# A change to a kernel

A Trainium2 kernel in raw Bass. Each change is traced through the code before it is run; then its result is given, and at the end why.

## The inputs

From the reference program:

~~~python
kernel_name = 'mk_prb_d1_jaxref_r4_2e98cc'
~~~

The reference program's inputs, by name, type and shape:

~~~text
L0_attn_x: float32 [4, 1024, 256]
L0_attn_Wq: float32 [256, 256]
L0_attn_bq: float32 [256]
L0_attn_Wk: float32 [256, 256]
L0_attn_bk: float32 [256]
L0_attn_Wv: float32 [256, 256]
L0_attn_bv: float32 [256]
L0_ffn_Wg: float32 [16, 256]
L0_ffn_We_gate: float32 [16, 128, 256]
L0_ffn_We_up: float32 [16, 128, 256]
L0_ffn_We_down: float32 [16, 256, 128]
L0_ffn_Ws_gate: float32 [512, 256]
L0_ffn_Ws_up: float32 [512, 256]
L0_ffn_Ws_down: float32 [256, 512]
L0_ffn_Wsg: float32 [1, 256]
~~~

## The kernel

This version passes the check below. Parts that the changes do not touch are left out, as marked.

~~~python
from contextlib import ExitStack
import numpy as np
import concourse.bass as bass
from concourse import mybir
F32 = mybir.dt.float32
F32R = mybir.dt.float32r
BF16 = mybir.dt.bfloat16
F16 = mybir.dt.float16
I32 = mybir.dt.int32
U32 = mybir.dt.uint32
ALU = mybir.AluOpType
ACT = mybir.ActivationFunctionType
X = mybir.AxisListType.X
P = 128
NB, NT, D = 4, 1024, 256
TILES = NB * NT // P
BT = NT // P
KD = D // P
NE, HID = 16, 128
SH = 512
SJ = SH // P
TOPK = 2
CT = 4
CHUNK = CT * P
NCH = TILES // CT
BLOCKS = TOPK * TILES + NE
PAIRS = BLOCKS // 2
RC = NE + 2
EPS = 1e-5
XR = 4
BANK = 512
MAPPED = 4
MAPS = TILES // MAPPED
MIDDLE = TILES * P // 2
HI, LO = 0, 1
PASSES = ((HI, HI), (HI, LO), (LO, HI))
def shape_constants():
# ... lines 38 to 40 left out
    before = [(e[:, None] == col[None, :] % NE) & (P // NE * c + j[:, None] < col[None, :] // NE)
              for c in range(TILES * NE // P)]
# ... lines 43 to 48 left out
    f = np.concatenate([
        np.eye(P, dtype=np.float32),
        np.tile(np.arange(NE, dtype=np.float32), (P, 1)),
        np.tile((np.arange(NE)[None, :] <= np.arange(NE)[:, None]).reshape(-1).astype(np.float32), (P, 1)),
        np.tile(np.arange(P, dtype=np.float32), (P, 1)),
# ... lines 54 to 56 left out
ORDER = [*range(4), *range(12, NE), *range(4, 12)]
AWAY = range(2, 6)
QT = TILES // 4
PER = P // NE
ROOTS = ((0,), (1,), (2, 3), (4, 5, 6, 7))
def plan():
    steps, held, unsplit, unmapped = [], [], list(range(NE)), list(range(-1, MAPS + 1))
    known = {"slots": False, "blocks": False}
    def hidden_held():
        while held:
            steps.append(("hidden", *held.pop(0)))
# ... lines 68 to 85 left out
    def up(c, j):
        steps.append(("gate_up", c, j))
        held.append((c, j))
        if j >= 2 or (c, j) == (0, 1):
            hidden_held()
        expert_next(c)
    def down(c, m):
        steps.append(("down", c, m))
        if m == 1:
            hidden_held()
# ... lines 96 to 101 left out
    def shared_next():
        part, c, n = shared.pop(0)
        part(c, n)
    def map_next():
        g = unmapped.pop(0)
        if 0 < g:
            steps.append(("rows_map", g - 1))
        if g + 1 < MAPS:
            steps.append(("slot_hots", g + 1))
        if not unmapped:
            steps.append(("rows_known",))
    def normed_root(*chunks):
        steps.append(("root", *chunks))
        steps.append(("invert", *chunks))
# ... lines 116 to 121 left out
    normed_root(2, 3)
    steps += [("norm", 2), ("logits", 0), ("shared_weights", 4), ("shared_weights", 5)]
    shared_next()
    for c in range(2, NCH + 1):
        if c < NCH:
            steps.append(("tokens_in", c))
        if c < 4:
# ... lines 129 to 131 left out
        if c + 1 < NCH:
            steps.append(("norm", c + 1))
        shared_next()
        steps.append(("logits", c - 1))
        if c % 2 == 0:
            steps.append(("best_experts", c // 2 - 1))
        if c == NCH:
            steps.append(("chosen",))
        shared_next()
    steps += [("counts",), ("expert_load", 0), ("expert_load", 1)]
    shared_next()
    steps += [("ranks",), ("slot_sums",)]
# ... lines 144 to 147 left out
        shared_next()
        if n % 2 == 0:
            map_next()
    steps += [("experts_of_blocks",), ("pair_scores",)]
    known["blocks"] = True
    while shared:
        shared_next()
# ... lines 155 to 176 left out
        if b in beside:
            steps.append(beside[b])
    beside = {1: ("values", 0), 3: ("values", 1), 5: ("heads", 0), 7: ("heads", 1)}
    steps += [("keys_load", 1), ("heads", 0, 0), ("values", 0, 0), ("gather", 0), ("gather", 1)]
    for n in range(TILES + 2):
        b, t = n // BT + 1, n % BT
        if 0 < n <= TILES:
            steps.append(("probs", n - 1))
        if n < TILES:
# ... lines 186 to 188 left out
            if b < NB and t in beside:
                kind, u = beside[t]
                steps.append((kind, b, u))
            if 1 < b < NB and t == 0:
                steps.append(("keys_load", b))
        if n > 1:
            steps += [("weigh", n - 2), ("finish", n - 2)]
            if n < TILES:
                steps.append(("gather", n))
    return steps
class Places:
    def __init__(self, steps):
        self.nth, seen = {}, {}
        for step in steps:
            seen[step[0]] = self.nth[step] = seen.get(step[0], 0) + 1
        self.before, in_bank = {}, {}
        ring, turn, summed = 0, 0, False
        for step in steps:
            kind = step[0]
            banks = []
            if kind == "tokens_in":
                banks = [(("turn", (turn + k) % 2), (*step, k)) for k in range(KD)]
                turn += KD
            elif kind == "rows_map":
                banks = [(("turn", turn % 2), step)]
                turn += 1
            elif kind in ("blk_turn", "mix"):
# ... lines 216 to 231 left out
    def natural(w):
        return w.reshape(-1, P, w.shape[1]).transpose(1, 0, 2)
    def turned(w):
        return w.T.reshape(-1, P, w.shape[0]).transpose(1, 0, 2)
    router = np.concatenate([Wg, Wsg, np.zeros((RC - NE - 1, D), Wg.dtype)])
# ... lines 237 to 246 left out
def build(nc, x, bv, Wqkv, bqk_in, Wr, We, Ws, const_f, const_b, out):
    steps = plan()
    places = Places(steps)
    nth, before = places.nth, places.before
    ctx = ExitStack()
    with ctx:
        top = [(nc.sbuf_base + 63) // 64 * 64]
        def region(nbytes):
            at = top[0]
            top[0] += (nbytes + 31) // 32 * 32
            assert top[0] <= nc.sbuf_usable_end, top[0]
            return at
        def at(name, off, shape, dt=F32):
            return nc.alloc_sbuf_tensor_at(name, shape, dt, offset=off)
        def own(name, shape, dt=F32):
            size = 4 if dt in (F32, F32R, I32, U32) else 2
            return at(name, region(size * int(np.prod(shape[1:]))), shape, dt)
        acc = own("acc", [P, TILES, D])
        EWC = 3 * D
        PART = 4 * KD * NT
        r_ew = region(4 * NE * 2 * EWC)
# ... lines 268 to 271 left out
        XTC = 4 * 2 * KD * CHUNK
# ... lines 273 to 278 left out
        def place_of(expert):
            return r_ew + expert * 2 * EWC * 4
        xT_room = [at(f"xT{c}", r_xt + c * XTC, [P, 2, KD, CHUNK], F32R) for c in range(2)]
        xT_away = [at(f"xT{c}", place_of(4) + n * XTC, [P, 2, KD, CHUNK], F32R) for n, c in enumerate(AWAY)]
        xn = [at("xn0", r_xn, [P, CT, D]), at("xn1", place_of(4) + len(AWAY) * XTC, [P, CT, D])]
        logits_sb = at("logits_sb", place_of(12), [P, TILES, RC])
        shift_w = at("shift_w", place_of(11) + 2048, [P, KD, D])
        router_f = at("router_f", place_of(11) + 5120, [P, KD, RC])
        places16 = at("places16", place_of(11) + 5376, [P, P], F16)
        bq_wide = at("bq_wide", place_of(11) + 2048 + 4 * KD * D, [P, KD, P])
# ... lines 289 to 295 left out
        place_hot = at("place_hot", place_of(10), [P, 2, MAPPED * TOPK, P], F16)
        block_hot = at("block_hot", place_of(10) + 2 * 2 * MAPPED * TOPK * P,
                       [P, 2, MAPPED * TOPK, BLOCKS], F16)
        blk_x = at("blk_x", r_xn, [P, XR, 2, D])
        blk_xT = at("blk_xT", r_xt, [P, 2, 2, 2 * KD * P], F32R)
        blk_sil = at("blk_sil", r_h, [P, 2, 2, HID])
        blk_h = at("blk_h", r_h + 2048, [P, 2, 2, HID])
        blk_hT = at("blk_hT", r_h + 4096, [P, 2, 2, 2 * P], F32R)
        blk_y = at("blk_y", r_h + 8192, [P, XR, 2, D])
        w_mix, w_v = (at(n, r_w + i * 4 * 2 * KD * D, [P, 2, KD, D], F32R) for i, n in enumerate(("w_mix", "w_v")))
        wqk = at("wqk", r_w + 4 * 4 * KD * D, [P, 2, 2, KD, D], F32R)
        xbT = [[at("xbT_hi", r_w + 4 * 4 * KD * D, [P, KD, NT], F32R),
                at("xbT_lo", r_xt + 4 * 2 * 2 * 2 * KD * P, [P, KD, NT], F32R)],
               [at("xbT_hi1", r_ew + 2 * PART, [P, KD, NT], F32R), at("xbT_lo1", r_ew + 3 * PART, [P, KD, NT], F32R)]]
        r_xr = r_w + 4 * 4 * KD * D + PART
        qT = at("qT", r_ew, [P, 2, KD, NT], F32R)
        vv = at("vv", r_ew + 6 * PART, [P, 2, 2, BT, D], F32R)
# ... lines 313 to 317 left out
        ident = cf[:, 0:P]
        iota_e = cf[:, P:P + NE]
        tri_e = cf[:, P + NE:P + NE + NE * NE]
        iota_p = cf[:, P + NE + NE * NE:P + NE + NE * NE + P]
        iota_b = iota_p[:, 0:BLOCKS]
        token = cf[:, P + NE + NE * NE + P:P + NE + NE * NE + P + TILES]
        cb = own("cb", [P, P + 2 + NE], BF16)
        earlier = cb[:, 0:P]
        ones = cb[:, P:P + 1]
        same_e = cb[:, P + 2:P + 2 + NE]
        CB = P + 2 + NE
        router = own("router", [P, 2, KD, RC], F32R)
        sil = own("sil", [P, 2, BANK])
        moments = own("moments", [P, TILES, 2])
        bn_stats_out = own("bn_stats_out", [P, TILES, 6])
# ... lines 333 to 338 left out
        rstd = own("rstd", [P, TILES])
# ... lines 340 to 342 left out
        slotf = own("slotf", [P, TOPK, TILES])
        slot = own("slot", [P, TOPK, TILES], U32)
        slot_i = own("slot_i", [P, 2, TOPK, TILES], I32)
        slot_blk = own("slot_blk", [P, TOPK, TILES])
        slot_place = own("slot_place", [P, TILES, TOPK], F16)
# ... lines 348 to 365 left out
        ps = ctx.enter_context(nc.psum_tensor("ps", [P, 8, BANK], F32))
        rows = nc.dram_tensor("rows", (TILES * P, D), F32, kind="Internal").ap()
        rows_t = rows.rearrange("(i p) d -> p i d", p=P)
        keys = nc.dram_tensor("keys", (NCH, P, 2, KD, CHUNK), F32, kind="Internal").ap()
        ytab = nc.dram_tensor("ytab", (BLOCKS * P, D), F32, kind="Internal").ap()
        x_t = x.rearrange("(i p) d -> p i d", p=P)
        out_t = out.rearrange("(i p) d -> p i d", p=P)
        SCALE = float(D) ** -0.5
        def sem(name):
            return ctx.enter_context(nc.semaphore(name))
        ident_loaded, router_loaded, const_f_loaded = sem("ident_loaded"), sem("router_loaded"), sem("const_f_loaded")
# ... lines 377 to 379 left out
        expert_loaded = [sem(f"expert_loaded{n}") for n in range(2)]
        qkv_loaded = [sem(f"qkv_loaded{n}") for n in range(3)]
        keys_stored = [sem(f"keys_stored{c}") for c in range(NCH)]
        keys_loaded = [sem(f"keys_loaded{r}") for r in range(2)]
        blk_loaded = [sem(f"blk_loaded{n}") for n in range(XR)]
        zero_made = sem("zero_made")
        rows_stored = [sem(f"rows_stored{n}") for n in range(2)]
        y_stored = [sem(f"y_stored{n}") for n in range(XR)]
        gathered = [sem(f"gathered{n}") for n in range(2)]
        out_stored = sem("out_stored")
        stats, moments_made, var_made, root_made, inverted = (
            sem(n) for n in ("stats", "moments_made", "var_made", "root_made", "inverted"))
        normed_p, normed_a = sem("normed_p"), sem("normed_a")
        router_hi, router_lo = sem("router_hi"), sem("router_lo")
        turned, logits_made, logits_copied = sem("turned"), sem("logits_made"), sem("logits_copied")
        tops, top_index, tanh_made, scored = sem("tops"), sem("top_index"), sem("tanh_made"), sem("scored")
        routed, routed_pe = sem("routed"), sem("routed_pe")
        slot_parted, place_hot_made, block_hot_made, rows_mapped, rows_summed = (
            sem(n) for n in ("slot_parted", "place_hot_made", "block_hot_made", "rows_mapped", "rows_summed"))
        shared_hi, shared_lo, expert_hi, expert_lo = (
            sem(n) for n in ("shared_hi", "shared_lo", "expert_hi", "expert_lo"))
        xT_hi, xT_lo = sem("xT_hi"), sem("xT_lo")
# ... lines 402 to 407 left out
        shift_loaded, bq_widened, shift_summed, shift_made, shifted = (
            sem(n) for n in ("shift_loaded", "bq_widened", "shift_summed", "shift_made", "shifted"))
# ... lines 410 to 412 left out
        projected, head_hi, head_lo, v_projected, v_biased, v_hi, v_lo = (
            sem(n) for n in ("projected", "head_hi", "head_lo", "v_projected", "v_biased", "v_hi", "v_lo"))
        scores_made, max_made, exp_made, probs_turned, pT_hi, pT_lo, sum_inverted, weighed, z_added, moe_added = (
            sem(n) for n in ("scores_made", "max_made", "exp_made", "probs_turned", "pT_hi", "pT_lo", "sum_inverted",
                             "weighed", "z_added", "moe_added"))
        TURNS = KD * NCH
        ROUTED = {"ek": 2, "gap": 3, "hot": 6, "totals": 7, "summed": 14, "slots": 19, "blocks": 22}
        Y_LAST = 16 * (PAIRS // XR)
        ROWS_LAST = 16 * (NCH // 2)
        def inverse_of(c):
            return 5 * [c in group for group in ROOTS].index(True) + 4
        def xT_of(c):
            return xT_away[c - AWAY[0]] if c in AWAY else xT_room[c % 2]
        def chunks_of(chunks):
            return slice(CT * chunks[0], CT * chunks[-1] + CT)
        def down_bank(c, m):
            return 6 + before[("down", c, m)][0]
        def sync_program(e):
            def load_x(c):
                e.dma_start(acc[:, CT * c:CT * c + CT, :], x_t[:, CT * c:CT * c + CT, :]).then_inc(x_loaded[c], 16)
            def load_shared(n):
                cols = slice(n * KD * SH, (n + 1) * KD * SH)
                e.dma_start(stage_s[:, cols], Ws[:, cols]).then_inc(shared_loaded[n], 16)
            def load_expert(n):
                e.dma_start(stage_e[:, n % 2, :], We[ORDER[n]]).then_inc(expert_loaded[n % 2], 16)
# ... lines 438 to 451 left out
            for kind, *a in steps:
                if kind == "expert_load":
                    load_expert(a[0])
                elif kind == "norm":
                    c = a[0]
                    e.wait_ge(normed_p, CT // 2 * (c + 1))
                    e.wait_ge(normed_a, CT // 2 * (c + 1))
                    e.dma_start(rows_t[:, CT * c:CT * c + CT, :], xn[c % 2][:, :, :]).then_inc(rows_stored[c % 2], 16)
                elif kind == "logits":
# ... lines 461 to 471 left out
                elif kind == "blk_down":
                    b, y = a[0], a[0] % XR
                    e.wait_ge(y_copied_a if b % 2 else y_copied_v, b // 2 + 1)
                    e.dma_start(ytab[b * 2 * P:(b + 1) * 2 * P, :].rearrange("(n p) d -> p n d", p=P),
                                blk_y[:, y, :, :]).then_inc(y_stored[y], 16)
                elif kind == "keys_load":
                    b, r = a[0], a[0] % 2
                    if b == 0:
                        e.wait_ge(mixed, KD)
                        e.wait_ge(up, SJ * NCH)
                        for s in keys_stored:
                            e.wait_ge(s, 16)
                    elif b == 1:
                        e.wait_ge(blk_downed, 2 * PAIRS)
                    else:
                        e.wait_ge(scores_made, 2 * (b - 1) * BT)
                    for u in range(2):
                        for part in (HI, LO):
                            e.dma_start(xbT[r][part][:, :, u * CHUNK:(u + 1) * CHUNK].bitcast(F32),
# ... lines 491 to 495 left out
            e.wait_ge(out_stored, 16 * TILES)
        def pool_program(e):
            e.memset(zero[:, :], 0.0).then_inc(zero_made, 1)
            for kind, *a in steps:
                if kind == "norm":
                    c = a[0]
                    e.wait_ge(inverted, inverse_of(c))
                    if c >= 2:
                        e.wait_ge(turned, KD * (c - 1))
                        e.wait_ge(rows_stored[c % 2], 16 * (c // 2))
                    for n in range(CT // 2):
                        i = CT * c + n
                        e.tensor_scalar(xn[c % 2][:, n, :], acc[:, i, :], moments[:, i, 0:1], rstd[:, i:i + 1],
                                        ALU.subtract, ALU.mult).then_inc(normed_p, 1)
                elif kind == "slot_hots":
                    g = a[0]
                    e.wait_ge(slot_parted, 4)
                    if g >= 2:
                        e.wait_ge(rows_mapped, g - 1)
                    for n in range(MAPPED):
                        i = MAPPED * g + n
                        for k in range(TOPK):
                            e.tensor_scalar(block_hot[:, g % 2, n * TOPK + k, :], iota_b, slot_blk[:, k, i:i + 1],
                                            token[:, i:i + 1], ALU.is_equal, ALU.mult).then_inc(block_hot_made, 1)
                elif kind == "row_shift":
                    e.wait_ge(shift_loaded, 32)
                    e.tensor_copy(bq_wide[:, :, :], bqk[:, 0, :].unsqueeze(2).to_broadcast([P, KD, P])).then_inc(
                        bq_widened, 1)
                elif kind == "blk_load":
                    b, q = a[0], a[0] % XR
                    if b == 0:
                        e.wait_ge(rows_summed, MAPS + 1)
                        for s in rows_stored:
                            e.wait_ge(s, ROWS_LAST)
                        e.wait_ge(turned, TURNS)
                    if b == 2:
                        e.wait_ge(expert_lo, NE)
                    if b >= XR:
                        e.wait_ge(blk_turned, b - XR + 1)
                    for n in range(2):
                        e.indirect_dma_start(
                            out=blk_x[:, q, n, :], out_offset=None, in_=rows,
                            in_offset=bass.IndirectOffsetOnAxis(ap=row[:, 2 * b + n:2 * b + n + 1], axis=0),
                            bounds_check=TILES * P - 1, oob_is_err=True).then_inc(blk_loaded[q], 16)
                elif kind == "gather":
                    i, r = a[0], a[0] % 2
                    if i == 0:
                        for s in y_stored:
                            e.wait_ge(s, Y_LAST)
                        e.wait_ge(blk_turned, PAIRS)
                    if i >= 2:
                        e.wait_ge(moe_added, TOPK * (i - 1))
                    for k in range(TOPK):
                        e.indirect_dma_start(
                            out=rows_y[:, r, k, :], out_offset=None, in_=ytab,
                            in_offset=bass.IndirectOffsetOnAxis(ap=slot[:, k, i:i + 1], axis=0),
                            bounds_check=BLOCKS * P - 1, oob_is_err=True).then_inc(gathered[r], 16)
        def tensor_program(e):
            def product(dst, stationary, moving, done, steps=KD):
                n, total = 0, steps * len(PASSES)
                for k in range(steps):
                    for p, q in PASSES:
                        ins = e.matmul(dst, stationary(p, k), moving(q, k), start=(n == 0), stop=(n == total - 1))
                        n += 1
                ins.then_inc(done, 1)
            def turn(dst, srcs, done):
                for n, s in enumerate(srcs):
                    ins = e.transpose(dst[:, n * P:(n + 1) * P], s, ident)
                ins.then_inc(done, 1)
            def turn_bank(who):
                bank, prev = before[who]
                if prev is None:
                    pass
                elif prev[0] == "tokens_in":
                    e.wait_ge(xT_lo, KD * prev[1] + prev[2] + 1)
                elif prev[0] == "rows_map":
                    e.wait_ge(rows_summed, nth[prev])
                elif prev[0] == "mix":
                    e.wait_ge(mix_lo, nth[prev])
                elif prev[0] == "mix_bias":
                    e.wait_ge(bias_made, 1)
                elif prev[0] == "blk_turn":
                    e.wait_ge(blk_xT_lo, nth[prev])
                return bank
            def ring_banks(who):
                r, prev = before[who]
                if prev is None and r == 0:
                    e.wait_ge(blk_xT_lo, PAIRS)
                elif prev is None:
                    e.wait_ge(blk_hidden, PAIRS)
                elif prev[0] == "heads":
                    e.wait_ge(head_lo, 2 * nth[prev])
                elif prev[0] == "values":
                    e.wait_ge(v_biased, nth[prev])
                elif prev[0] == "scores":
                    e.wait_ge(exp_made, prev[1] + 1)
                return 2 * r
            expert_of = {}
            def weights(b, n, part, c0, width):
                return expert_w[:, bass.ds(expert_of[2 * b + n], 1), part, c0:c0 + width].rearrange("p a c -> p (a c)")
            for kind, *a in steps:
                if kind == "tokens_in":
                    c = a[0]
                    if c == 0:
                        e.wait_ge(ident_loaded, 16)
                    e.wait_ge(normed_p, CT // 2 * (c + 1))
                    e.wait_ge(normed_a, CT // 2 * (c + 1))
                    for k in range(KD):
                        b = turn_bank(("tokens_in", c, k))
# ... lines 605 to 615 left out
                elif kind == "logits":
                    c = a[0]
                    if c == 0:
                        e.wait_ge(shift_made, 2)
                        e.wait_ge(router_lo, 1)
                    e.wait_ge(xT_lo, KD * (c + 1))
                    if c * CT % QT == 0 and c > 0:
                        e.wait_ge(logits_copied, c * CT // QT)
                    for n in range(CT):
                        i = CT * c + n
                        product(ps[:, 7, i % QT * RC:(i % QT + 1) * RC],
                                lambda p, k: xT_of(c)[:, p, k, n * P:(n + 1) * P],
                                lambda q, k: router[:, q, k, :], logits_made)
                elif kind == "gate_up":
                    c, j = a
                    at = SJ * c + j
# ... lines 632 to 679 left out
                elif kind == "rows_map":
                    g = a[0]
                    bank = turn_bank(("rows_map", g))
                    e.wait_ge(place_hot_made, g + 1)
                    e.wait_ge(block_hot_made, MAPPED * TOPK * (g + 1))
                    for n in range(MAPPED * TOPK):
                        ins = e.matmul(ps[:, bank, 0:BLOCKS], place_hot[:, g % 2, n, :], block_hot[:, g % 2, n, :],
                                       start=(n == 0), stop=(n == MAPPED * TOPK - 1))
# ... lines 688 to 749 left out
                elif kind == "heads":
# ... lines 751 to 754 left out
                        e.wait_ge(keys_loaded[0], 64)
                    for m in range(2):
                        product(ps[:, b0 + m, :], lambda p, k: w_mix[:, p, k, m * P:(m + 1) * P],
                                lambda q, k: xbT[b % 2][q][:, k, u * CHUNK:(u + 1) * CHUNK], projected)
                elif kind == "values":
                    b, u = a
                    b0 = ring_banks(("values", b, u))
                    if (b, u) == (0, 0):
                        e.wait_ge(qkv_lo, 3)
                    if u == 0:
                        e.wait_ge(keys_loaded[b % 2], 64 * (b // 2 + 1))
                    for m in range(CT):
                        t = u * CT + m
                        product(ps[:, b0 + m // 2, m % 2 * D:(m % 2 + 1) * D],
                                lambda p, k: xbT[b % 2][p][:, k, t * P:(t + 1) * P], lambda q, k: w_v[:, q, k, :],
                                v_projected)
                elif kind == "scores":
                    n = a[0]
# ... lines 773 to 777 left out
                        e.wait_ge(head_lo, 2 * nth[("heads", b, 1)])
                    for half in range(2):
                        product(ps[:, b0 + half, :], lambda p, k: qT[:, p, k, t * P:(t + 1) * P],
                                lambda q, k: xbT[b % 2][q][:, k, half * CHUNK:(half + 1) * CHUNK], scores_made)
                elif kind == "probs":
                    n = a[0]
                    e.wait_ge(exp_made, n + 1)
# ... lines 785 to 805 left out
        def scalar_program(e):
            def copied(hi, src, done):
                e.activation(hi, src, ACT.Copy).then_inc(done, 1)
# ... lines 809 to 814 left out
            for kind, *a in steps:
# ... lines 816 to 829 left out
                elif kind == "row_shift":
# ... lines 831 to 833 left out
                                 scale=SCALE).then_inc(shift_made, 1)
                    e.activation(bqbk[:, :], ps[:, 7, BANK - 2:BANK - 1], ACT.Copy, scale=SCALE).then_inc(shift_made, 1)
                    e.wait_ge(shift_made, 1)
                    copied(router[:, HI, :, :], router_f[:, :, :], router_hi)
                elif kind == "best_experts":
                    q = a[0]
                    qs = slice(q * QT, (q + 1) * QT)
                    e.wait_ge(logits_copied, q + 1)
                    e.activation(score[:, 2, qs], logits_sb[:, qs, NE], ACT.Tanh, scale=0.5).then_inc(tanh_made, 1)
                elif kind == "tokens_in":
                    c = a[0]
# ... lines 845 to 973 left out
        def vector_program(e):
            def remainder(lo, src, hi, done):
                e.tensor_tensor(lo, src, hi.bitcast(F32), ALU.subtract).then_inc(done, 1)
            for kind, *a in steps:
# ... lines 978 to 1002 left out
                                           op0=ALU.mult, op1=ALU.mult).then_inc(inverted, 1)
                elif kind == "row_shift":
                    e.wait_ge(router_hi, 1)
                    remainder(router[:, LO, :, :], router_f[:, :, :], router[:, HI, :, :], router_lo)
                elif kind == "best_experts":
                    q = a[0]
                    qs = slice(q * QT, (q + 1) * QT)
                    e.wait_ge(logits_made, (q + 1) * QT)
                    e.tensor_copy(logits_sb[:, qs, :], ps[:, 7, 0:QT * RC].rearrange("p (t n) -> p t n", n=RC)).then_inc(
                        logits_copied, 1)
                    e.wait_ge(logits_copied, q + 1)
                    for i in range(q * QT, (q + 1) * QT):
                        e.max(top8[:, i, :], logits_sb[:, i, 0:NE]).then_inc(tops, 1)
                    e.wait_ge(tops, (q + 1) * QT)
# ... lines 1017 to 1109 left out
                elif kind == "slot_parts":
# ... lines 1111 to 1114 left out
                                    ALU.logical_shift_right).then_inc(slot_parted, 1)
                    e.wait_ge(slot_parted, 2)
                    e.tensor_copy(slot_blk[:, :, :], slot_i[:, 1, :, :]).then_inc(slot_parted, 1)
                    e.tensor_copy(places16[:, :], iota_p)
                    e.wait_ge(slot_parted, 3)
                    e.scalar_tensor_tensor(out=slot_place[:, :, :].rearrange("p i k -> p k i"), in0=slot_blk[:, :, :],
                                           scalar=-float(P), in1=slotf[:, :, :], op0=ALU.mult,
                                           op1=ALU.add).then_inc(slot_parted, 1)
                elif kind == "slot_hots":
                    g = a[0]
                    e.wait_ge(slot_parted, 4)
                    if g >= 2:
                        e.wait_ge(rows_mapped, g - 1)
                    place = slot_place[:, MAPPED * g:MAPPED * (g + 1), :].rearrange("p i k -> p (i k)")
                    e.tensor_tensor(place_hot[:, g % 2, :, :],
                                    places16[:, :].unsqueeze(1).to_broadcast([P, MAPPED * TOPK, P]),
                                    place.unsqueeze(2).to_broadcast([P, MAPPED * TOPK, P]),
                                    ALU.is_equal).then_inc(place_hot_made, 1)
# ... lines 1133 to 1267 left out
def kernel(**inputs):
# ... lines 1269 to 1281 left out
    for name, a in given.items():
        arrays[f"in_{name}"] = a
        args.append(nc.dram_tensor(f"in_{name}", a.shape, mybir.dt.from_np(a.dtype), kind="ExternalInput").ap())
    args.append(nc.dram_tensor("out_0", (NB * NT, D), F32, kind="ExternalOutput").ap())
# ... lines 1286 to 1289 left out
~~~

## The check

Each version is built for the chip and then run in the instruction-level simulator with its race detector on. The run must end, and the outputs must be finite and agree with the reference within bounds. A version can fail by a data race, a semaphore race, a deadlock, NaN or inf, wrong values, a read of memory that it has not written, or a refusal by the build. The simulator fills memory that was never written with NaN and refuses most reads of bytes that still belong to an earlier tile. The race detector takes semaphore waits and drains, with what follows from them, as order. Queue order serves between TensorE's matmuls and transposes, except in the row-tile case below; on another engine it does not order a compute instruction's write after an earlier compute instruction's read, whatever the distance. It also counts as data races, when nothing orders them, two engines on one PSUM bank and 32-partition quadrant, reads included; two matmuls from different row tiles of one tiling mode into one bank and quadrant; and two Pool instructions in which different Q7 cores both read or both write the same 16 partitions, the cores being counted from each operand's start partition. A wait on an engine's compute instruction covers its earlier compute instructions. Most reads of SBUF or PSUM bytes last written under another tensor's name are refused, padding included.

## Change 1, to the kernel above

~~~diff
--- before.py
+++ after.py
@@ -26,6 +26,7 @@
 BLOCKS = TOPK * TILES + NE
 PAIRS = BLOCKS // 2
 RC = NE + 2
+RLO, RP = 32, 64
 EPS = 1e-5
 XR = 4
 BANK = 512
@@ -122,6 +123,7 @@
     normed_root(2, 3)
     steps += [("norm", 2), ("logits", 0), ("shared_weights", 4), ("shared_weights", 5)]
     shared_next()
+    steps += [("logits_turn", 0), ("logits", 1)]
     for c in range(2, NCH + 1):
         if c < NCH:
             steps.append(("tokens_in", c))
@@ -132,12 +134,15 @@
         if c + 1 < NCH:
             steps.append(("norm", c + 1))
         shared_next()
-        steps.append(("logits", c - 1))
+        if c > 2:
+            steps.append(("logits", c - 1))
+        shared_next()
+        steps.append(("logits_turn", c - 1))
         if c % 2 == 0:
             steps.append(("best_experts", c // 2 - 1))
-        if c == NCH:
-            steps.append(("chosen",))
-        shared_next()
+    steps.append(("chosen",))
+    shared_next()
+    shared_next()
     steps += [("counts",), ("expert_load", 0), ("expert_load", 1)]
     shared_next()
     steps += [("ranks",), ("slot_sums",)]
@@ -148,7 +153,7 @@
         shared_next()
         if n % 2 == 0:
             map_next()
-    steps += [("experts_of_blocks",), ("pair_scores",)]
+    steps += [("row_slots",), ("experts_of_blocks",), ("pair_scores",)]
     known["blocks"] = True
     while shared:
         shared_next()
@@ -177,7 +182,7 @@
         if b in beside:
             steps.append(beside[b])
     beside = {1: ("values", 0), 3: ("values", 1), 5: ("heads", 0), 7: ("heads", 1)}
-    steps += [("keys_load", 1), ("heads", 0, 0), ("values", 0, 0), ("gather", 0), ("gather", 1)]
+    steps += [("keys_load", 1), ("keys_load", 2), ("heads", 0, 0), ("values", 0, 0), ("gather", 0), ("gather", 1)]
     for n in range(TILES + 2):
         b, t = n // BT + 1, n % BT
         if 0 < n <= TILES:
@@ -189,8 +194,8 @@
             if b < NB and t in beside:
                 kind, u = beside[t]
                 steps.append((kind, b, u))
-            if 1 < b < NB and t == 0:
-                steps.append(("keys_load", b))
+            if n == BT:
+                steps.append(("keys_load", 3))
         if n > 1:
             steps += [("weigh", n - 2), ("finish", n - 2)]
             if n < TILES:
@@ -209,7 +214,7 @@
             if kind == "tokens_in":
                 banks = [(("turn", (turn + k) % 2), (*step, k)) for k in range(KD)]
                 turn += KD
-            elif kind == "rows_map":
+            elif kind in ("logits", "rows_map"):
                 banks = [(("turn", turn % 2), step)]
                 turn += 1
             elif kind in ("blk_turn", "mix"):
@@ -282,6 +287,8 @@
         xT_away = [at(f"xT{c}", place_of(4) + n * XTC, [P, 2, KD, CHUNK], F32R) for n, c in enumerate(AWAY)]
         xn = [at("xn0", r_xn, [P, CT, D]), at("xn1", place_of(4) + len(AWAY) * XTC, [P, CT, D])]
         logits_sb = at("logits_sb", place_of(12), [P, TILES, RC])
+        router = at("router", place_of(11) + 1024, [P, KD, P], F32R)
+        logits_t = at("logits_t", place_of(12) + 2560, [P, BANK])
         shift_w = at("shift_w", place_of(11) + 2048, [P, KD, D])
         router_f = at("router_f", place_of(11) + 5120, [P, KD, RC])
         places16 = at("places16", place_of(11) + 5376, [P, P], F16)
@@ -296,6 +303,8 @@
         place_hot = at("place_hot", place_of(10), [P, 2, MAPPED * TOPK, P], F16)
         block_hot = at("block_hot", place_of(10) + 2 * 2 * MAPPED * TOPK * P,
                        [P, 2, MAPPED * TOPK, BLOCKS], F16)
+        slot_blk16 = at("slot_blk16", place_of(11) + 512, [P, TILES, TOPK], F16)
+        token16 = at("token16", place_of(11) + 512 + 2 * TILES * TOPK, [P, TILES], F16)
         blk_x = at("blk_x", r_xn, [P, XR, 2, D])
         blk_xT = at("blk_xT", r_xt, [P, 2, 2, 2 * KD * P], F32R)
         blk_sil = at("blk_sil", r_h, [P, 2, 2, HID])
@@ -306,7 +315,8 @@
         wqk = at("wqk", r_w + 4 * 4 * KD * D, [P, 2, 2, KD, D], F32R)
         xbT = [[at("xbT_hi", r_w + 4 * 4 * KD * D, [P, KD, NT], F32R),
                 at("xbT_lo", r_xt + 4 * 2 * 2 * 2 * KD * P, [P, KD, NT], F32R)],
-               [at("xbT_hi1", r_ew + 2 * PART, [P, KD, NT], F32R), at("xbT_lo1", r_ew + 3 * PART, [P, KD, NT], F32R)]]
+               *([at(f"xbT_hi{n}", r_ew + 2 * n * PART, [P, KD, NT], F32R),
+                  at(f"xbT_lo{n}", r_ew + (2 * n + 1) * PART, [P, KD, NT], F32R)] for n in (1, 2))]
         r_xr = r_w + 4 * 4 * KD * D + PART
         qT = at("qT", r_ew, [P, 2, KD, NT], F32R)
         vv = at("vv", r_ew + 6 * PART, [P, 2, 2, BT, D], F32R)
@@ -326,7 +336,6 @@
         ones = cb[:, P:P + 1]
         same_e = cb[:, P + 2:P + 2 + NE]
         CB = P + 2 + NE
-        router = own("router", [P, 2, KD, RC], F32R)
         sil = own("sil", [P, 2, BANK])
         moments = own("moments", [P, TILES, 2])
         bn_stats_out = own("bn_stats_out", [P, TILES, 6])
@@ -380,7 +389,7 @@
         expert_loaded = [sem(f"expert_loaded{n}") for n in range(2)]
         qkv_loaded = [sem(f"qkv_loaded{n}") for n in range(3)]
         keys_stored = [sem(f"keys_stored{c}") for c in range(NCH)]
-        keys_loaded = [sem(f"keys_loaded{r}") for r in range(2)]
+        keys_loaded = [sem(f"keys_loaded{r}") for r in range(3)]
         blk_loaded = [sem(f"blk_loaded{n}") for n in range(XR)]
         zero_made = sem("zero_made")
         rows_stored = [sem(f"rows_stored{n}") for n in range(2)]
@@ -389,13 +398,16 @@
         out_stored = sem("out_stored")
         stats, moments_made, var_made, root_made, inverted = (
             sem(n) for n in ("stats", "moments_made", "var_made", "root_made", "inverted"))
-        normed_p, normed_a = sem("normed_p"), sem("normed_a")
-        router_hi, router_lo = sem("router_hi"), sem("router_lo")
+        normed_v, normed_p, normed_a = sem("normed_v"), sem("normed_p"), sem("normed_a")
+        router_blank, router_hi, router_lo = sem("router_blank"), sem("router_hi"), sem("router_lo")
+        summed_t, logits_t_copied = sem("summed_t"), sem("logits_t_copied")
         turned, logits_made, logits_copied = sem("turned"), sem("logits_made"), sem("logits_copied")
         tops, top_index, tanh_made, scored = sem("tops"), sem("top_index"), sem("tanh_made"), sem("scored")
         routed, routed_pe = sem("routed"), sem("routed_pe")
-        slot_parted, place_hot_made, block_hot_made, rows_mapped, rows_summed = (
-            sem(n) for n in ("slot_parted", "place_hot_made", "block_hot_made", "rows_mapped", "rows_summed"))
+        token_made = sem("token_made")
+        slot_parted, place_hot_made, block_hot_found, block_hot_made, rows_mapped, rows_summed = (
+            sem(n) for n in ("slot_parted", "place_hot_made", "block_hot_found", "block_hot_made", "rows_mapped",
+                             "rows_summed"))
         shared_hi, shared_lo, expert_hi, expert_lo = (
             sem(n) for n in ("shared_hi", "shared_lo", "expert_hi", "expert_lo"))
         xT_hi, xT_lo = sem("xT_hi"), sem("xT_lo")
@@ -423,6 +435,10 @@
             return 5 * [c in group for group in ROOTS].index(True) + 4
         def xT_of(c):
             return xT_away[c - AWAY[0]] if c in AWAY else xT_room[c % 2]
+        def normed(e, c, n, done):
+            i = CT * c + n
+            e.tensor_scalar(xn[c % 2][:, n, :], acc[:, i, :], moments[:, i, 0:1], rstd[:, i:i + 1],
+                            ALU.subtract, ALU.mult).then_inc(done, 1)
         def chunks_of(chunks):
             return slice(CT * chunks[0], CT * chunks[-1] + CT)
         def down_bank(c, m):
@@ -454,7 +470,10 @@
                     load_expert(a[0])
                 elif kind == "norm":
                     c = a[0]
-                    e.wait_ge(normed_p, CT // 2 * (c + 1))
+                    if c == 0:
+                        e.wait_ge(normed_v, CT // 2)
+                    else:
+                        e.wait_ge(normed_p, CT // 2 * c)
                     e.wait_ge(normed_a, CT // 2 * (c + 1))
                     e.dma_start(rows_t[:, CT * c:CT * c + CT, :], xn[c % 2][:, :, :]).then_inc(rows_stored[c % 2], 16)
                 elif kind == "logits":
@@ -472,10 +491,10 @@
                 elif kind == "blk_down":
                     b, y = a[0], a[0] % XR
                     e.wait_ge(y_copied_a if b % 2 else y_copied_v, b // 2 + 1)
-                    e.dma_start(ytab[b * 2 * P:(b + 1) * 2 * P, :].rearrange("(n p) d -> p n d", p=P),
+                    e.dma_start(ytab[b * 2 * P:(b + 1) * 2 * P, :].rearrange("(p n) d -> p n d", p=P),
                                 blk_y[:, y, :, :]).then_inc(y_stored[y], 16)
                 elif kind == "keys_load":
-                    b, r = a[0], a[0] % 2
+                    b, r = a[0], a[0] % 3
                     if b == 0:
                         e.wait_ge(mixed, KD)
                         e.wait_ge(up, SJ * NCH)
@@ -483,8 +502,8 @@
                             e.wait_ge(s, 16)
                     elif b == 1:
                         e.wait_ge(blk_downed, 2 * PAIRS)
-                    else:
-                        e.wait_ge(scores_made, 2 * (b - 1) * BT)
+                    elif b == 3:
+                        e.wait_ge(scores_made, 2 * BT)
                     for u in range(2):
                         for part in (HI, LO):
                             e.dma_start(xbT[r][part][:, :, u * CHUNK:(u + 1) * CHUNK].bitcast(F32),
@@ -496,27 +515,28 @@
             e.wait_ge(out_stored, 16 * TILES)
         def pool_program(e):
             e.memset(zero[:, :], 0.0).then_inc(zero_made, 1)
+            e.memset(router[:, :, :].bitcast(F32), 0.0).then_inc(router_blank, 1)
             for kind, *a in steps:
-                if kind == "norm":
+                if kind == "norm" and a[0] > 0:
                     c = a[0]
                     e.wait_ge(inverted, inverse_of(c))
                     if c >= 2:
                         e.wait_ge(turned, KD * (c - 1))
                         e.wait_ge(rows_stored[c % 2], 16 * (c // 2))
                     for n in range(CT // 2):
-                        i = CT * c + n
-                        e.tensor_scalar(xn[c % 2][:, n, :], acc[:, i, :], moments[:, i, 0:1], rstd[:, i:i + 1],
-                                        ALU.subtract, ALU.mult).then_inc(normed_p, 1)
+                        normed(e, c, n, normed_p)
                 elif kind == "slot_hots":
                     g = a[0]
-                    e.wait_ge(slot_parted, 4)
-                    if g >= 2:
-                        e.wait_ge(rows_mapped, g - 1)
-                    for n in range(MAPPED):
-                        i = MAPPED * g + n
-                        for k in range(TOPK):
-                            e.tensor_scalar(block_hot[:, g % 2, n * TOPK + k, :], iota_b, slot_blk[:, k, i:i + 1],
-                                            token[:, i:i + 1], ALU.is_equal, ALU.mult).then_inc(block_hot_made, 1)
+                    if g == 0:
+                        e.wait_ge(const_f_loaded, 16)
+                        e.tensor_copy(token16[:, :], token).then_inc(token_made, 1)
+                        e.wait_ge(token_made, 1)
+                    found = block_hot[:, g % 2, :, :].rearrange("p (i k) b -> p i k b", k=TOPK)
+                    tokens = token16[:, MAPPED * g:MAPPED * (g + 1)]
+                    e.wait_ge(block_hot_found, g + 1)
+                    e.tensor_tensor(found.rearrange("p i k b -> p i (k b)"), found.rearrange("p i k b -> p i (k b)"),
+                                    tokens.unsqueeze(2).to_broadcast([P, MAPPED, TOPK * BLOCKS]),
+                                    ALU.mult).then_inc(block_hot_made, 1)
                 elif kind == "row_shift":
                     e.wait_ge(shift_loaded, 32)
                     e.tensor_copy(bq_wide[:, :, :], bqk[:, 0, :].unsqueeze(2).to_broadcast([P, KD, P])).then_inc(
@@ -540,6 +560,7 @@
                 elif kind == "gather":
                     i, r = a[0], a[0] % 2
                     if i == 0:
+                        e.wait_ge(slot_parted, 10)
                         for s in y_stored:
                             e.wait_ge(s, Y_LAST)
                         e.wait_ge(blk_turned, PAIRS)
@@ -568,6 +589,8 @@
                     pass
                 elif prev[0] == "tokens_in":
                     e.wait_ge(xT_lo, KD * prev[1] + prev[2] + 1)
+                elif prev[0] == "logits":
+                    e.wait_ge(logits_t_copied, nth[prev])
                 elif prev[0] == "rows_map":
                     e.wait_ge(rows_summed, nth[prev])
                 elif prev[0] == "mix":
@@ -598,7 +621,10 @@
                     c = a[0]
                     if c == 0:
                         e.wait_ge(ident_loaded, 16)
-                    e.wait_ge(normed_p, CT // 2 * (c + 1))
+                    if c == 0:
+                        e.wait_ge(normed_v, CT // 2)
+                    else:
+                        e.wait_ge(normed_p, CT // 2 * c)
                     e.wait_ge(normed_a, CT // 2 * (c + 1))
                     for k in range(KD):
                         b = turn_bank(("tokens_in", c, k))
@@ -616,16 +642,26 @@
                 elif kind == "logits":
                     c = a[0]
                     if c == 0:
-                        e.wait_ge(shift_made, 2)
                         e.wait_ge(router_lo, 1)
                     e.wait_ge(xT_lo, KD * (c + 1))
-                    if c * CT % QT == 0 and c > 0:
-                        e.wait_ge(logits_copied, c * CT // QT)
+                    bank, at = turn_bank(("logits", c)), 0
+                    for k in range(KD):
+                        for q in (HI, LO):
+                            ins = e.matmul(ps[:, bank, :], router[:, k, :], xT_of(c)[:, q, k, :], start=(at == 0),
+                                           stop=(at == 2 * KD - 1))
+                            at += 1
+                    ins.then_inc(summed_t, 1)
+                elif kind == "logits_turn":
+                    c = a[0]
+                    e.wait_ge(logits_t_copied, c + 1)
+                    if c == 0:
+                        e.wait_ge(shift_made, 2)
+                    elif c * CT % QT == 0:
+                        e.wait_ge(logits_copied, 2 * (c * CT // QT))
                     for n in range(CT):
                         i = CT * c + n
-                        product(ps[:, 7, i % QT * RC:(i % QT + 1) * RC],
-                                lambda p, k: xT_of(c)[:, p, k, n * P:(n + 1) * P],
-                                lambda q, k: router[:, q, k, :], logits_made)
+                        e.transpose(ps[:, 7, i % QT * RP:(i % QT + 1) * RP], logits_t[0:RP, n * P:(n + 1) * P],
+                                    ident[0:RP, 0:RP]).then_inc(logits_made, 1)
                 elif kind == "gate_up":
                     c, j = a
                     at = SJ * c + j
@@ -681,7 +717,7 @@
                     g = a[0]
                     bank = turn_bank(("rows_map", g))
                     e.wait_ge(place_hot_made, g + 1)
-                    e.wait_ge(block_hot_made, MAPPED * TOPK * (g + 1))
+                    e.wait_ge(block_hot_made, g + 1)
                     for n in range(MAPPED * TOPK):
                         ins = e.matmul(ps[:, bank, 0:BLOCKS], place_hot[:, g % 2, n, :], block_hot[:, g % 2, n, :],
                                        start=(n == 0), stop=(n == MAPPED * TOPK - 1))
@@ -755,18 +791,18 @@
                         e.wait_ge(keys_loaded[0], 64)
                     for m in range(2):
                         product(ps[:, b0 + m, :], lambda p, k: w_mix[:, p, k, m * P:(m + 1) * P],
-                                lambda q, k: xbT[b % 2][q][:, k, u * CHUNK:(u + 1) * CHUNK], projected)
+                                lambda q, k: xbT[b % 3][q][:, k, u * CHUNK:(u + 1) * CHUNK], projected)
                 elif kind == "values":
                     b, u = a
                     b0 = ring_banks(("values", b, u))
                     if (b, u) == (0, 0):
                         e.wait_ge(qkv_lo, 3)
                     if u == 0:
-                        e.wait_ge(keys_loaded[b % 2], 64 * (b // 2 + 1))
+                        e.wait_ge(keys_loaded[b % 3], 64 * (b // 3 + 1))
                     for m in range(CT):
                         t = u * CT + m
                         product(ps[:, b0 + m // 2, m % 2 * D:(m % 2 + 1) * D],
-                                lambda p, k: xbT[b % 2][p][:, k, t * P:(t + 1) * P], lambda q, k: w_v[:, q, k, :],
+                                lambda p, k: xbT[b % 3][p][:, k, t * P:(t + 1) * P], lambda q, k: w_v[:, q, k, :],
                                 v_projected)
                 elif kind == "scores":
                     n = a[0]
@@ -778,7 +814,7 @@
                         e.wait_ge(head_lo, 2 * nth[("heads", b, 1)])
                     for half in range(2):
                         product(ps[:, b0 + half, :], lambda p, k: qT[:, p, k, t * P:(t + 1) * P],
-                                lambda q, k: xbT[b % 2][q][:, k, half * CHUNK:(half + 1) * CHUNK], scores_made)
+                                lambda q, k: xbT[b % 3][q][:, k, half * CHUNK:(half + 1) * CHUNK], scores_made)
                 elif kind == "probs":
                     n = a[0]
                     e.wait_ge(exp_made, n + 1)
@@ -834,11 +870,18 @@
                                  scale=SCALE).then_inc(shift_made, 1)
                     e.activation(bqbk[:, :], ps[:, 7, BANK - 2:BANK - 1], ACT.Copy, scale=SCALE).then_inc(shift_made, 1)
                     e.wait_ge(shift_made, 1)
-                    copied(router[:, HI, :, :], router_f[:, :, :], router_hi)
+                    e.wait_ge(router_blank, 1)
+                    copied(router[:, :, 0:RC], router_f[:, :, :], router_hi)
+                elif kind == "logits":
+                    c = a[0]
+                    e.wait_ge(summed_t, c + 1)
+                    if c > 0:
+                        e.wait_ge(logits_made, CT * c)
+                    copied(logits_t[0:RP, :], ps[0:RP, before[("logits", c)][0], :], logits_t_copied)
                 elif kind == "best_experts":
                     q = a[0]
                     qs = slice(q * QT, (q + 1) * QT)
-                    e.wait_ge(logits_copied, q + 1)
+                    e.wait_ge(logits_copied, 2 * (q + 1))
                     e.activation(score[:, 2, qs], logits_sb[:, qs, NE], ACT.Tanh, scale=0.5).then_inc(tanh_made, 1)
                 elif kind == "tokens_in":
                     c = a[0]
@@ -1003,14 +1046,21 @@
                                            op0=ALU.mult, op1=ALU.mult).then_inc(inverted, 1)
                 elif kind == "row_shift":
                     e.wait_ge(router_hi, 1)
-                    remainder(router[:, LO, :, :], router_f[:, :, :], router[:, HI, :, :], router_lo)
+                    remainder(router[:, :, RLO:RLO + RC], router_f[:, :, :], router[:, :, 0:RC], router_lo)
+                elif kind == "norm" and a[0] == 0:
+                    e.wait_ge(inverted, inverse_of(0))
+                    for n in range(CT // 2):
+                        normed(e, 0, n, normed_v)
                 elif kind == "best_experts":
                     q = a[0]
                     qs = slice(q * QT, (q + 1) * QT)
                     e.wait_ge(logits_made, (q + 1) * QT)
-                    e.tensor_copy(logits_sb[:, qs, :], ps[:, 7, 0:QT * RC].rearrange("p (t n) -> p t n", n=RC)).then_inc(
-                        logits_copied, 1)
-                    e.wait_ge(logits_copied, q + 1)
+                    both = ps[:, 7, :].rearrange("p (t n) -> p t n", n=RP)
+                    e.tensor_copy(logits_sb[:, qs, :], both[:, :, 0:RC]).then_inc(logits_copied, 1)
+                    e.wait_ge(logits_copied, 2 * q + 1)
+                    e.tensor_tensor(logits_sb[:, qs, :], logits_sb[:, qs, :], both[:, :, RLO:RLO + RC],
+                                    ALU.add).then_inc(logits_copied, 1)
+                    e.wait_ge(logits_copied, 2 * (q + 1))
                     for i in range(q * QT, (q + 1) * QT):
                         e.max(top8[:, i, :], logits_sb[:, i, 0:NE]).then_inc(tops, 1)
                     e.wait_ge(tops, (q + 1) * QT)
@@ -1115,17 +1165,34 @@
                                     ALU.logical_shift_right).then_inc(slot_parted, 1)
                     e.wait_ge(slot_parted, 2)
                     e.tensor_copy(slot_blk[:, :, :], slot_i[:, 1, :, :]).then_inc(slot_parted, 1)
-                    e.tensor_copy(places16[:, :], iota_p)
-                    e.wait_ge(slot_parted, 3)
+                    e.tensor_copy(slot_blk16[:, :, :].rearrange("p i k -> p k i"), slot_i[:, 1, :, :]).then_inc(slot_parted, 1)
+                    e.tensor_copy(places16[:, :], iota_p).then_inc(slot_parted, 1)
+                    e.wait_ge(slot_parted, 5)
                     e.scalar_tensor_tensor(out=slot_place[:, :, :].rearrange("p i k -> p k i"), in0=slot_blk[:, :, :],
                                            scalar=-float(P), in1=slotf[:, :, :], op0=ALU.mult,
                                            op1=ALU.add).then_inc(slot_parted, 1)
+                elif kind == "row_slots":
+                    e.tensor_scalar(slot_i[:, 1, :, :], slot_i[:, 0, :, :], P.bit_length(), None,
+                                    ALU.logical_shift_right).then_inc(slot_parted, 1)
+                    e.wait_ge(slot_parted, 7)
+                    e.scalar_tensor_tensor(out=slotf[:, :, :], in0=slot_i[:, 1, :, :], scalar=2.0 * P - 2.0,
+                                           in1=slot_blk[:, :, :], op0=ALU.mult, op1=ALU.add).then_inc(slot_parted, 1)
+                    e.wait_ge(slot_parted, 10)
+                    e.scalar_tensor_tensor(out=slotf[:, :, :], in0=slot_place[:, :, :].rearrange("p i k -> p k i"),
+                                           scalar=2.0, in1=slotf[:, :, :], op0=ALU.mult, op1=ALU.add).then_inc(slot_parted, 1)
+                    e.wait_ge(slot_parted, 9)
+                    e.tensor_copy(slot[:, :, :], slotf[:, :, :]).then_inc(slot_parted, 1)
                 elif kind == "slot_hots":
                     g = a[0]
-                    e.wait_ge(slot_parted, 4)
+                    e.wait_ge(slot_parted, 6)
                     if g >= 2:
                         e.wait_ge(rows_mapped, g - 1)
                     place = slot_place[:, MAPPED * g:MAPPED * (g + 1), :].rearrange("p i k -> p (i k)")
+                    blk = slot_blk16[:, MAPPED * g:MAPPED * (g + 1), :].rearrange("p i k -> p (i k)")
+                    e.tensor_tensor(block_hot[:, g % 2, :, :],
+                                    places16[:, 0:BLOCKS].unsqueeze(1).to_broadcast([P, MAPPED * TOPK, BLOCKS]),
+                                    blk.unsqueeze(2).to_broadcast([P, MAPPED * TOPK, BLOCKS]),
+                                    ALU.is_equal).then_inc(block_hot_found, 1)
                     e.tensor_tensor(place_hot[:, g % 2, :, :],
                                     places16[:, :].unsqueeze(1).to_broadcast([P, MAPPED * TOPK, P]),
                                     place.unsqueeze(2).to_broadcast([P, MAPPED * TOPK, P]),
~~~

### Trace

1. The diff, in order.
- Constants: `RLO, RP = 32, 64`.
- `plan`: adds `logits_turn` steps, moves `("logits", 1)` before the loop, moves `chosen`, adds `row_slots`, issues `keys_load` 2 early and 3 at `n == BT`.
- `Places`: `logits` takes a turn bank.
- Buffers: `router` moves to `place_of(11) + 1024` as `[P, KD, P]`; new `logits_t`, `slot_blk16`, `token16`; a third `xbT` pair.
- Semaphores: three `keys_loaded`; new `normed_v`, `router_blank`, `summed_t`, `logits_t_copied`, `token_made`, `block_hot_found`.
- Helper `normed`; norm 0's Pool half goes to Vector; sync and PE waits are adapted.
- `ytab` store becomes `(p n)`; `keys_load` uses `% 3`.
- Pool: zeroes `router`, multiplies `block_hot` by `token16`, and its first gather waits `slot_parted` 10.
- PE: transposed logits in a turn bank, then transposes into bank 7.
- Scalar: copies router hi and `logits_t`.
- Vector: adds the two logit halves, makes `slot_blk16`, recomputes `slot` in `row_slots`, makes both one-hots.

2. Plan order of logits. Before the loop: `logits` 0, `logits_turn` 0, `logits` 1. At c=2: turn 1, then `best_experts` 0. At c=3: `logits` 2, turn 2. At c=8: `logits` 7, turn 7, `best_experts` 3. Each chunk is summed and turned once. Lines of `plan` around it are partly left out, but the printed ones give a consistent sequence.

3. Placement. An expert slot is 2·768·4 = 6144 bytes. `place_hot` takes 2·8·128·2 = 4096 and `block_hot` 2·8·80·2 = 2560, together 6656, so they end at `place_of(11) + 512`. `slot_blk16` takes 512..640 and `token16` 640..704. `router` takes 1024..2048 and `shift_w` starts at 2048. `logits_sb` is 32·18·4 = 2304, so `logits_t` at 2560 clears it and ends at 4608. `xT_away` and `xn1` take 36864 bytes, ending exactly at `place_of(10)`. These do not overlap.

4. Third key buffer. PART is 8192; `qT` holds parts 0..1, the pairs hold 2..5, and `vv` starts at 6. `keys_load` 2 has no wait of its own, but sync meets `blk_downed` for b=1 first, in its own program. For b=3, r=0 is refilled after `scores_made` 2·8 = 16, the last score of block 0. `keys_loaded[b % 3]` reaches 64 for b=0..2 and 128 for b=3, which matches `64 * (b // 3 + 1)`.

5. Router operands. Can a matmul read unwritten columns? Pool zeroes all 128 columns; Scalar waits `router_blank` 1 before writing 0..17, and Vector waits `router_hi` before writing 32..49. PE waits `router_lo` 1, which follows both. Every column is written.

6. Logits matmul and copy. Four matmuls of 512 columns fill one bank, with `start` only on the first. Scalar waits `summed_t` c+1 and, for c>0, `logits_made` 4c before overwriting `logits_t`; PE's turn waits `logits_t_copied` c+1. The next holder of the turn bank waits `logits_t_copied` at `nth[prev]`, c+1. Order is held both ways.

7. Bank 7. Each transpose writes 64 columns, so eight tiles fill 512. For c=2 PE waits `logits_copied` 2, c=4 waits 4, c=6 waits 6. Vector makes two increments per quarter, the second being the add, whose PSUM read is thus covered. The add waits 2q+1, after the copy. For c=0, `shift_made` 2 protects the earlier use of the bank by Scalar. The add has only one PSUM input, which the Trainium skill permits on VectorE.

8. Norm 0. Vector makes `normed_v` 2; sync and PE wait for it at c=0. For c>0 they wait `normed_p` 2c, which Pool's chunks 1..c supply. Counts agree.

9. One-hots. Vector waits `rows_mapped` g-1 for g>=2, writes `block_hot` and increments `block_hot_found`; Pool waits g+1, multiplies in place and increments `block_hot_made`; PE waits g+1. `token16` is made and waited on at g=0. Its tokens are at most 31 if they are tile numbers, but the constant's lines are left out. The ordering holds.

10. `slot_parts` counts. `e.wait_ge(slot_parted, 2)` follows two increments, in the old version as in the new; the first of the two is among left-out lines. The old total of 4 agrees with its reader, `wait_ge(slot_parted, 4)`. Now `slot_blk` gives 3, `slot_blk16` 4, `places16` 5; Vector waits 5; `slot_place` gives 6. `slot_hots` waits 6, consistent.

11. `row_slots` arithmetic. `P.bit_length()` is 8, so the shift yields pair b. The new row should be 256b + 2·place + n for block 2b+n. The code forms 254b + (2b+n), then adds 2·place: the same number. The `(p n)` store matches it. Values stay below 2^24, so fp32 is exact.

12. `row_slots` waits, run by hand from 6. The shift increments to 7. `e.wait_ge(slot_parted, 7)` passes. The first `scalar_tensor_tensor` increments to 8. Next stands `e.wait_ge(slot_parted, 10)`. What can bring 10? The second `scalar_tensor_tensor` would give 9 and `e.tensor_copy(slot[:, :, :], slotf[:, :, :])` would give 10, but both are behind this wait in Vector's own program.

13. Could another engine raise it? Every printed increment of `slot_parted` is in `vector_program`; Pool and Vector otherwise only wait on it. Pool's gather waits 10, the full count 6 + 4. Later left-out Vector code could not run either, since Vector stands at the wait. The value stays at 8, two short.

14. Consequence. Vector never reaches `experts_of_blocks` or later steps; Pool's `wait_ge(slot_parted, 10)` and everything after it also stall. `row_slots` occurs once, on every schedule, so this is no matter of timing.

15. Weighing. Steps 2 to 11 show no earlier fault in the printed lines, and the arithmetic is right. The certain fault is Vector waiting for 10 when only 8 increments can precede the wait. The forecast is a deadlock at `row_slots`, before any output is finished.

Verdict before the run: it deadlocks (chance of passing: 2 in 100).

### Result

The version deadlocked.

~~~text
DeadlockException: Deadlock detected!
simulate(): machine quiescent with 58 timeline(s) still parked — deadlock:
  core 0 I-1525: parked on SemWait { wait: SyncWait { sync_type: semaphore, id: 171, ant_name: Some("block_hot_found"), wait_mode: sem_ge_imm, wait_value: Some(4), wait_reg: None }, receive_overhead_ns: 35 }
  core 0 I-210: parked on SemWait { wait: SyncWait { sync_type: semaphore, id: 178, ant_name: Some("expert_lo"), wait_mode: sem_ge_imm, wait_value: Some(5), wait_reg: None }, receive_overhead_ns: 0 }
  core 0 I-2507: parked on SemWait { wait: SyncWait { sync_type: semaphore, id: 169, ant_name: Some("slot_parted"), wait_mode: sem_ge_imm, wait_value: Some(10), wait_reg: None }, receive_overhead_ns: 7 }
[cut]
~~~

## Trying a fix

Step 12 found this fault: the parked `slot_parted` wait of I-2507, value 10, is Vector's in `row_slots`; Pool's `block_hot_found` 4 stalls behind it. The repair must wait for the first sum there, count 8. The following 9 and the gather's 10 are right.

~~~diff
--- before.py
+++ after.py
@@ -1178,5 +1178,5 @@
                     e.scalar_tensor_tensor(out=slotf[:, :, :], in0=slot_i[:, 1, :, :], scalar=2.0 * P - 2.0,
                                            in1=slot_blk[:, :, :], op0=ALU.mult, op1=ALU.add).then_inc(slot_parted, 1)
-                    e.wait_ge(slot_parted, 10)
+                    e.wait_ge(slot_parted, 8)
                     e.scalar_tensor_tensor(out=slotf[:, :, :], in0=slot_place[:, :, :].rearrange("p i k -> p k i"),
                                            scalar=2.0, in1=slotf[:, :, :], op0=ALU.mult, op1=ALU.add).then_inc(slot_parted, 1)
~~~

With 8, the wait passes once the first sum is in `slotf`; the second sum raises 9, the copy into `slot` raises 10, and the gather is released. No buffer or count is added. The remaining risk is a fault that the early stop hid, in the key buffers or a left-out reader of `logits_copied`. The printed waits agree, so a pass is likely. Chance of passing: 88 in 100.

The patched version passed the check.

The run confirms that 8 is a count Vector can reach, and that no second fault the check looks for stood behind the first; the patched version was not run on a chip. The patch cures the fault: the wait still covers the write of `slotf` that the next line reads, and no part of the change is given up. That Pool's stall followed from Vector's rests partly on left-out lines of `plan`.

## Why change 1 failed

The rule comes from the code: a wait in an engine's in-order program cannot be met by increments that stand behind it in that program; the missing counts must then come from another engine, and no printed line on another engine raises `slot_parted`.

Before the change `row_slots` did not exist, and the waits in `slot_parts` asked only for increments ahead of them.

A chip would hang as well (not run): the Trainium skill's page on hangs lists an unsatisfiable semaphore wait among the causes.

The trace in hindsight. The forecast was right, and by the real cause. Steps 12 and 13 decided it, and they hold.

Step 14 names only Pool's wait in the gather: the message shows that Pool had stopped earlier, at its `slot_hots` wait for `g` = 3.

Steps 2, 9 and 10 leaned on left-out lines: parts of `plan`, the token constant, and the first `slot_parted` increment. The pass of the patched version settles these under the checker, and likewise the placement, router and bank orders in steps 3 to 9, which it keeps. Step 13's reliance on printed increments alone is borne out by the deadlock.

To carry over. Where a change adds increments and waits on one counting semaphore inside one engine's program, count the value that each wait can reach from the increments ahead of it, and from those of other engines that do not themselves depend on the wait, and check that whatever lies behind the wait is not needed to meet it.
